# A change to a kernel

A Trainium2 kernel in Tile for eight cores. Each change is traced through the code before it is run; then its result is given, and at the end why.

## The inputs

From the reference program:

~~~python
kernel_name = 'mk_early_fusion_d1_tok_img1024_r4_4831ce'
~~~

The reference program's inputs, by name, type and shape, before any split over the cores:

~~~text
x: bfloat16 [16, 3, 96, 96]
txt: bfloat16 [16, 32, 256]
L0_tok_cls_token: bfloat16 [1, 1, 256]
L0_tok_cls_pos_embedding: bfloat16 [1, 1, 256]
L0_tok_ln1_g: bfloat16 [768]
L0_tok_ln1_b: bfloat16 [768]
L0_tok_W: bfloat16 [768, 256]
L0_tok_bias: bfloat16 [256]
L0_tok_ln2_g: bfloat16 [256]
L0_tok_ln2_b: bfloat16 [256]
L0_attn_wq: bfloat16 [256, 256]
L0_attn_wk: bfloat16 [256, 256]
L0_attn_wv: bfloat16 [256, 256]
L0_ffn_shared_up: bfloat16 [1, 256, 1024]
L0_ffn_shared_down: bfloat16 [1, 1024, 256]
L0_ffn_routed_up: bfloat16 [8, 256, 1024]
L0_ffn_routed_down: bfloat16 [8, 1024, 256]
L0_ffn_router_w: bfloat16 [256, 8]
~~~

## The kernel

This version passes the check below.

~~~python
import numpy as np
import ml_dtypes
from concourse import mybir
from concourse.libnrt import PhysicalAddress
from concourse.replica_groups import get_dma_mask_from_physical, logical_to_physical_core_id
BF = mybir.dt.bfloat16
F32 = mybir.dt.float32
F16 = mybir.dt.float16
ALU = mybir.AluOpType
ACT = mybir.ActivationFunctionType
AX = mybir.AxisListType
EPS = 1e-5
NP_, NT = 72, 66
NTOK = NP_ + NT
def input_shard_spec():
    s = ("core_a", "core_b", "hbm")
    return {"x": (s, None, None, None), "txt": (s, None, None)}
def _consts():
    bf = ml_dtypes.bfloat16
    ppos = np.tile(np.arange(1, 37), 2)
    tpos = np.concatenate([np.tile(np.arange(37, 69), 2), [0, 0]])
    pos = np.concatenate([ppos, tpos]).astype(np.float32)
    i = np.arange(128, dtype=np.float32)
    theta = np.power(np.float32(10000.0), -2.0 * (i - 1.0) / 256).astype(np.float32)
    ang = (pos[:, None] * theta[None, :]).astype(np.float32)
    cos, sin = np.cos(ang).T, np.sin(ang).T
    rope = (np.stack([cos, sin, -sin], 1) / 4.0).reshape(128, 414)
    yy, xx = np.meshgrid(np.arange(6), np.arange(6), indexing="ij")
    omega = np.arange(64, dtype=np.float32) / np.float32(63)
    omega = (1.0 / np.power(np.float32(10000.0), omega)).astype(np.float32)
    y = yy.reshape(-1)[:, None].astype(np.float32) * omega[None]
    x = xx.reshape(-1)[:, None].astype(np.float32) * omega[None]
    pe = np.concatenate([np.sin(x), np.cos(x), np.sin(y), np.cos(y)], 1).astype(np.float32)
    pe2 = np.concatenate([pe, pe], 0)
    pb = np.repeat([0, 1], 36)
    tb = np.concatenate([np.repeat([0, 1], 32), [0, 1]])
    bat = np.concatenate([pb, tb])
    cbb = np.zeros((72, 276), np.float32)
    for r in range(72):
        cbb[r, pb[r] * 69 + ppos[r]] = 1
    for r in range(66):
        cbb[r, 138 + tb[r] * 69 + tpos[r]] = 1
    return rope.astype(np.float16), pe2, cbb.astype(bf)
def kernel(tc, ins, outs):
    nc = tc.nc
    out = outs[0]
    rope_c, pe_c, cbb_c = _consts()
    pe_c = pe_c.astype(np.float16)
    pe_c = np.concatenate([pe_c, -pe_c.astype(np.float32).mean(1, keepdims=True)], 1).astype(np.float16)
    rope_d = nc.inline_tensor(rope_c, name="ropec")
    pe_d = nc.inline_tensor(pe_c, name="pec")
    cbb_d = nc.inline_tensor(cbb_c, name="cbbc")
    V, S, G, T = nc.vector, nc.scalar, nc.gpsimd, nc.tensor
    with tc.sbuf_pool(name="sb", bufs=1) as sb, tc.sbuf_pool(name="hid", bufs=5) as hp, \
            tc.psum_pool(name="ps", bufs=5) as ps, tc.psum_pool(name="pacc", bufs=1) as pacc:
        def bank(name, dt=F32):
            return ps.tile([128, 512 if dt == F32 else 1024], dt, name=name, tag="bank")
        with tc.manual_schedule():
            S.preload_act_table_set("abs_reciprocal_sqrt_and_small")
            XP = slice(64, 112)
            xs = sb.tile([112, 2, 6, 96], BF, name="xs")
            wsb = sb.tile([49, 16, 256], BF, name="wsb")
            idb = sb.tile([128, 128], BF, name="idb")
            msk = sb.tile([112, 16, 3], BF, name="msk")
            cbb = sb.tile([72, 276], BF, name="cbb")
            cf = sb.tile([128, 414], F16, name="cf")
            pe = sb.tile([NP_, 257], F16, name="pe")
            gst = sb.tile([112, 2, 48], BF, name="gst")
            tin = sb.tile([NT, 256], BF, name="tin")
            tps = sb.tile([NT, 256], BF, name="tps")
            wq = sb.tile([128, 2, 256], BF, name="wq")
            wk = sb.tile([128, 2, 256], BF, name="wk")
            wv = sb.tile([128, 2, 256], BF, name="wv")
            g2 = sb.tile([NP_, 256], BF, name="g2")
            b2 = sb.tile([NP_, 256], BF, name="b2")
            rwb = sb.tile([128, 2, 8], BF, name="rwb")
            lrow = sb.tile([100, 72], F16, name="lrow")
            x = ins["x"]
            wview = ins["L0_tok_W"].rearrange("(ph pw c) d -> c ph pw d", ph=16, pw=16, c=3)
            def ldx(e, b, c):
                e.dma_start(out=xs[64 + c * 16:80 + c * 16, b], in_=x[b, c].rearrange("(hp ph) w -> ph hp w", ph=16))
            def ldw(e, c):
                e.dma_start(out=wsb[c * 16:c * 16 + 16], in_=wview[c])
            SP = nc.sync
            def row1(ap):
                return ap.rearrange("(a d) -> a d", a=1)
            dum = sb.tile([128, 512], BF, name="dum")
            V.memset(dum[:], 0.0)
            def ldgb(e, k, nm):
                e.dma_start(out=gst[XP, k], in_=ins[nm].rearrange("(a p f) -> a p f", a=1, p=16).to_broadcast([3, 16, 48]))
            ldgb(G, 0, "L0_tok_ln1_g")
            V.memset(msk[XP], 0.0)
            V.memset(msk[64:80, :, 0], 1.0)
            V.memset(msk[64:96, :, 1], 1.0)
            V.memset(msk[64:80, :, 1], 0.0)
            V.memset(msk[96:112, :, 2], 1.0)
            ldx(G, 1, 2)
            ldw(G, 2)
            ldw(G, 1)
            G.dma_start(out=wsb[48:49, 15, :], in_=row1(ins["L0_tok_bias"]))
            for b, c in ((0, 0), (0, 1), (0, 2), (1, 0), (1, 1)):
                ldx(SP, b, c)
            ldw(SP, 0)
            ldgb(SP, 1, "L0_tok_ln1_b")
            SP.dma_start(out=tin[0:64], in_=ins["txt"].rearrange("b t d -> (b t) d"))
            G.dma_start(out=tin[64:66], in_=ins["L0_tok_cls_token"].rearrange("a b d -> (a b) d").to_broadcast([2, 256]))
            G.dma_start(out=tps[64:66], in_=ins["L0_tok_cls_pos_embedding"].rearrange("a b d -> (a b) d").to_broadcast([2, 256]))
            G.dma_start(out=b2[:], in_=row1(ins["L0_tok_ln2_b"]).to_broadcast([NP_, 256]))
            G.dma_start(out=pe[:], in_=pe_d[:])
            G.memset(idb[:], 0.0)
            G.affine_select(out=idb[:], in_=idb[:], compare_op=ALU.not_equal, fill=1.0, base=0, pattern=[[-1, 128]], channel_multiplier=1)
            G.memset(lrow[:], 0.0)
            G.tensor_copy(out=lrow[0:72], in_=idb[0:72, 0:72])
            G.dma_start(out=rwb[:], in_=ins["L0_ffn_router_w"].rearrange("(c p) e -> p c e", p=128))
            SP.dma_start(out=wq[:], in_=ins["L0_attn_wq"].rearrange("(p r) i -> p r i", r=2))
            SP.dma_start(out=wk[:], in_=ins["L0_attn_wk"].rearrange("(p r) i -> p r i", r=2))
            ups, dns = [], []
            srcs = [(ins["L0_ffn_shared_up"], ins["L0_ffn_shared_down"], 0)]
            srcs += [(ins["L0_ffn_routed_up"], ins["L0_ffn_routed_down"], e) for e in range(8)]
            for i in range(9):
                ups.append(sb.tile([128, 2, 1024], BF, name=f"u{i}"))
                dns.append(sb.tile([128, 8, 256], BF, name=f"d{i}"))
            def ldu(i):
                SP.dma_start(out=ups[i][:], in_=srcs[i][0][srcs[i][2]].rearrange("(c p) f -> p c f", p=128))
            def ldd(i):
                SP.dma_start(out=dns[i][:], in_=srcs[i][1][srcs[i][2]].rearrange("(p c) d -> p c d" if i else "(c p) d -> p c d", c=8))
            SP.dma_start(out=g2[:], in_=row1(ins["L0_tok_ln2_g"]).to_broadcast([NP_, 256]))
            SP.dma_start(out=wv[:], in_=ins["L0_attn_wv"].rearrange("(r p) i -> p r i", r=2))
            ldu(0)
            SP.dma_start(out=cf[:], in_=rope_d[:])
            SP.dma_start(out=cbb[:], in_=cbb_d[:])
            ldu(1)
            for i in range(2, 8):
                ldu(i)
                ldd(i - 2)
            ldd(6)
            ldu(8)
            ldd(7)
            for c0 in (0, 4):
                SP.dma_start(out=dns[8][:, c0:c0 + 4], in_=srcs[8][1][7].rearrange("(p c) d -> p c d", c=8)[:, c0:c0 + 4])
            ones = sb.tile([112, 4], BF, name="ones")
            V.memset(ones[:], 1.0)
            V.memset(xs[0:64], 0.0)
            xsq = sb.tile([112, 72, 16], BF, name="xsq")
            S.copy(out=xsq[0:64], in_=dum[0:64, 0:16].unsqueeze(1).to_broadcast([64, 72, 16]))
            oneh = sb.tile([100, 1], F16, name="oneh")
            V.memset(oneh[:], 0.0)
            V.memset(oneh[96:98], 1.0)
            V.memset(oneh[96:97], 0.0)
            eps_t = sb.tile([128, 1], F32, name="eps_t")
            V.memset(eps_t[:], EPS)
            mab = sb.tile([100, 2], F32, name="mab")
            V.memset(mab[96:100, 0:1], 0.0)
            V.memset(mab[96:97, 0:1], -1.0 / 768)
            V.memset(mab[96:100, 1:2], 1.0)
            V.memset(mab[96:97, 1:2], 0.0)
            xg = sb.tile([49, 16, 100], F16, name="xg")
            V.memset(xg[0:48, :, 72:96], 0.0)
            V.memset(xg[32:49, 15, :], 0.0)
            V.memset(xg[32:49, 15, 97:98], 1.0)
            y = [pacc.tile([128, 512], F32, name=f"y{dc}") for dc in range(2)]
            pfin = pacc.tile([128, 512], F32, name="pfin")
            def warm(k, src=None, n=128):
                a = dum if src is None else src
                for _ in range(k):
                    T.matmul(pfin[:, 0:n], lhsT=a[:, 0:128], rhs=a[:, 0:n], start=True, stop=True)
            warm(6, None, 512)
            pgb = y[1]
            gbs = sb.tile([112, 16], BF, name="gbs")
            xv = xs[:].rearrange("p b h (w q) -> p (b h w) q", q=16)
            pst = bank("pst")
            ps2 = bank("ps2")
            R = slice(96, 100)
            h = {}
            h["T"] = sb.tile([NT, 258], F16, name="hT")
            row = sb.tile([100, 6, 72], F32, name="row")
            gsel = sb.tile([112, 16, 3], BF, name="gsel")
            gv = gst[:].rearrange("p k (w c) -> p k w c", c=3)
            V.tensor_tensor(out=gsel[XP], in0=gv[XP, 0], in1=msk[XP], op=ALU.mult)
            with nc.allow_low_precision(reason="one of the three is not zero"):
                V.tensor_reduce(out=gbs[XP], in_=gsel[XP], axis=AX.X, op=ALU.add)
            V.tensor_copy(out=xg[0:48, :, 96], in_=gbs[XP])
            for b in range(2):
                bs = slice(b * 36, b * 36 + 36)
                V.tensor_tensor(out=xg[0:48, :, bs].rearrange("p q n -> p n q"), in0=xv[XP, bs, :],
                                in1=gbs[XP].unsqueeze(1).to_broadcast([48, 36, 16]), op=ALU.mult)
                S.activation(out=xsq[XP, bs, :], in_=xv[XP, bs, :], func=ACT.Square)
            for b in range(2):
                for dst, src in ((pst, xv), (ps2, xsq)):
                    for q in range(16):
                        T.matmul(dst[R, b * 36:b * 36 + 36], lhsT=ones[:], rhs=src[:, b * 36:b * 36 + 36, q], start=(q == 0), stop=(q == 15))
            S.activation(out=row[R, 1], in_=pst[R, 0:72], func=ACT.Square, scale=1.0 / 768)
            V.tensor_tensor(out=xg[0:48, :, 97:100], in0=gv[XP, 1], in1=msk[XP], op=ALU.mult)
            V.scalar_tensor_tensor(out=row[R, 2], in0=ps2[R, 0:72], scalar=1.0 / 768, in1=row[R, 1], op0=ALU.mult, op1=ALU.subtract)
            V.tensor_scalar(out=row[R, 0], in0=pst[R, 0:72], scalar1=mab[R, 0:1], scalar2=None, op0=ALU.mult)
            S.activation(out=row[R, 3], in_=row[R, 2], func=ACT.Abs_reciprocal_sqrt, bias=eps_t[R], scale=1.0)
            S.copy(out=h["T"][0:64, 0:256], in_=tin[0:64])
            cv = sb.tile([128, 385], BF, name="cv")
            G.memset(cv[:, 0:384], -1.0 / 256)
            G.memset(cv[:, 384:385], 1.0 / 256)
            G.tensor_scalar(out=cv[:, 128:256], in0=idb[:], scalar1=-1.0 / 256, scalar2=None, op0=ALU.add)
            badd = sb.tile([NP_, 256], F32, name="badd")
            G.tensor_tensor(out=badd[:], in0=b2[:], in1=pe[:, 0:256], op=ALU.add)
            rw = sb.tile([128, 2, 8], F32, name="rw")
            resb = sb.tile([69, 2, 256], F32, name="resb")
            idq = sb.tile([69, 69], BF, name="idq")
            h["P"] = sb.tile([NP_, 258], F16, name="hP")
            V.memset(h["T"][:, 256:257], 1.0)
            rope = cf[:, 0:414].rearrange("p (s n) -> p s n", s=3)
            rqk = sb.tile([128, 4, 2, 69], F16, name="rqk")
            vb_ = sb.tile([69, 2, 258], F16, name="vb_")
            V.memset(vb_[:, :, 257:258], 1.0)
            aTb = sb.tile([128, 2, 2, 69], F16, name="aTb")
            def bn(src, n, name):
                st = sb.tile([128, 6], F32, name="st_" + name)
                V.bn_stats(out=st[:n], in_=src)
                return st
            def ag(st, n, out_):
                V.bn_aggr(out=out_, in_=st[:n])
            def rst(n, name, var, bias=None, scale=1.0):
                r = sb.tile([128, 1], F32, name="rs_" + name)
                S.activation(out=r[:n], in_=var, func=ACT.Abs_reciprocal_sqrt,
                             bias=(eps_t[:n] if bias is None else bias), scale=scale)
                return r
            def tr_cen(pt, hx, n, rhs):
                for ic in range(2):
                    o = pt[:, ic * n:(ic + 1) * n]
                    T.matmul(o, lhsT=hx[:, ic * 128:(ic + 1) * 128], rhs=rhs, start=True, stop=False)
                    T.matmul(o, lhsT=hx[:, 257:258].to_broadcast([n, 128]), rhs=rhs, start=False, stop=True)
            def mm_qk(pq, n, cols, qk):
                w = wT["qk"[qk]]
                for s, r_ in enumerate((0, 1, 0)):
                    o = (qk * 3 + s) * n
                    for ic in range(2):
                        T.matmul(pq[:, o:o + n], lhsT=w[:, ic, r_, :], rhs=cols(ic), start=(ic == 0), stop=(ic == 1))
            def rope_mul(pq, n, tab, nm_, step):
                pqv = pq[:, 0:6 * n].rearrange("p (k s m) -> p k s m", k=2, s=3)
                t = sb.tile([128, 2, 2, n], F16, name=f"t{step}{nm_}")
                if step == 0:
                    V.tensor_tensor(out=t[:], in0=pqv[:, :, 0:2], op=ALU.mult,
                                    in1=tab[:, 0, :].unsqueeze(1).unsqueeze(1).to_broadcast([128, 2, 2, n]))
                else:
                    V.tensor_tensor(out=t[:], in0=pqv[:, :, 1:3], op=ALU.mult,
                                    in1=tab[:, 1:3, :].unsqueeze(1).to_broadcast([128, 2, 2, n]))
                return t[:].rearrange("p k s n -> p (k s) n")
            ptw, wT = {}, {}
            def tr_w(nm, w):
                ptw[nm] = bank("pt" + nm, BF)
                for ic in range(2):
                    for r in range(2):
                        T.transpose(ptw[nm][:, (ic * 2 + r) * 128:(ic * 2 + r + 1) * 128], w[:, r, ic * 128:(ic + 1) * 128], idb)
            def cp_w(nm):
                wT[nm] = sb.tile([128, 2, 2, 128], BF, name="wT" + nm)
                S.copy(out=wT[nm][:].rearrange("p a b c -> p (a b c)"), in_=ptw[nm][:, 0:512])
            nb = sb.tile([NP_, 4], F32, name="nb")
            jb = sb.tile([NP_, 256], BF, name="jb")
            pA = [bank("pA"), y[0]]
            kq = lambda q: 49 if q == 15 else 48
            for c in range(2):
                for q in range(16):
                    T.matmul(pA[c][:100, 0:128], lhsT=xg[0:kq(q), q, :], rhs=wsb[0:kq(q), q, c * 128:c * 128 + 128], start=(q == 0), stop=(q == 15))
            V.tensor_tensor(out=h["T"][64:66, 0:256], in0=tin[64:66], in1=tps[64:66], op=ALU.add)
            V.scalar_tensor_tensor(out=row[R, 4], in0=row[R, 2], scalar=EPS, in1=row[R, 3], op0=ALU.add, op1=ALU.mult)
            V.scalar_tensor_tensor(out=lrow[R], in0=row[R, 4], scalar=mab[R, 1:2], in1=row[R, 0], op0=ALU.mult, op1=ALU.add)
            mvT = sb.tile([NT, 2], F32, name="mvT")
            ag(bn(h["T"][:, 0:256], NT, "aT"), NT, mvT[:])
            uc = sb.tile([100, 256], F16, name="uc")
            ucs = sb.tile([100, 2], F16, name="ucs")
            with nc.allow_low_precision(reason="the sums stand beside the sixteen-bit rows they are sums of"):
                for c in range(2):
                    S.activation(out=uc[:, c * 128:c * 128 + 128], in_=pA[c][:100, 0:128], func=ACT.Copy, accum_out=ucs[:, c:c + 1])
                    if c == 0:
                        S.activation(out=jb[:], in_=b2[:], func=ACT.Copy, accum_out=nb[:, 0:1])
            rsT = rst(NT, "aT", mvT[:, 1:2])
            dgT = sb.tile([NT, NT], F16, name="dgT")
            S.activation(out=dgT[:], in_=idb[:NT, :NT], func=ACT.Copy, scale=rsT[:NT])
            pU, pU2 = bank("pU"), y[0]
            def ln2_half(c):
                T.matmul(pU[:72, c * 128:c * 128 + 128], lhsT=lrow[:], rhs=uc[:, c * 128:c * 128 + 128], start=True, stop=True)
            ln2_half(0)
            V.tensor_scalar(out=h["T"][:, 257:258], in0=mvT[:, 0:1], scalar1=-1.0, scalar2=None, op0=ALU.mult)
            tr_w("q", wq)
            ln2_half(1)
            for c in range(2):
                T.matmul(pU[:72, 256:257], lhsT=lrow[:], rhs=ucs[:, c:c + 1], start=(c == 0), stop=(c == 1))
            T.matmul(pU2[:72, 0:256], lhsT=lrow[:], rhs=uc[:], start=True, stop=True)
            T.matmul(pU2[:72, 256:257], lhsT=lrow[:], rhs=oneh[:], start=True, stop=True)
            yy = pU[:72, 0:256]
            tr_w("k", wk)
            pwv = bank("pwv")
            for ic in range(2):
                for r in range(2):
                    T.matmul(pwv[:, ic * 256:(ic + 1) * 256], lhsT=wv[:, r, ic * 128:(ic + 1) * 128],
                             rhs=cv[:, 128 - r * 128:384 - r * 128], start=(r == 0), stop=(r == 1))
            for ic in range(2):
                for r in range(2):
                    T.matmul(pgb[:, 300 + ic:301 + ic], lhsT=wv[:, r, ic * 128:(ic + 1) * 128], rhs=cv[:, 384:385],
                             start=(r == 0), stop=(r == 1))
            patT = bank("patT")
            tr_cen(patT, h["T"], NT, dgT[:])
            mng = sb.tile([72, 3], F32, name="mng")
            ssq = sb.tile([72, 1], F32, name="ssq")
            zz = sb.tile([NP_, 256], F32, name="zz")
            sqs = sb.tile([72, 256], BF, name="sqs")
            S.activation(out=mng[:, 2:3], in_=pU2[:72, 256:257], func=ACT.Square, scale=EPS ** 0.5)
            S.activation(out=sqs[:], in_=pU2[:72, 0:256], func=ACT.Square, accum_out=ssq[:])
            wT["q"] = sb.tile([128, 2, 2, 128], BF, name="wTq")
            V.tensor_copy(out=wT["q"][:].rearrange("p a b c -> p (a b c)"), in_=ptw["q"][:, 0:512])
            V.scalar_tensor_tensor(out=nb[:, 1:2], in0=nb[:, 0:1], scalar=-1.0 / 256, in1=pe[:, 256:257], op0=ALU.mult, op1=ALU.add)
            V.tensor_scalar(out=mng[:, 0:1], in0=pU[:72, 256:257], scalar1=-1.0 / 256, scalar2=None, op0=ALU.mult)
            V.scalar_tensor_tensor(out=mng[:, 1:2], in0=mng[:, 0:1], scalar=mng[:, 0:1], in1=mng[:, 2:3], op0=ALU.mult, op1=ALU.subtract)
            V.scalar_tensor_tensor(out=zz[:], in0=yy, scalar=mng[:, 0:1], in1=g2[:], op0=ALU.add, op1=ALU.mult, accum_out=nb[:, 2:3])
            rs2 = rst(72, "p2", ssq[:], mng[:, 1:2], -1.0 / 256)
            G.tensor_scalar(out=nb[:, 3:4], in0=nb[:, 2:3], scalar1=-1.0 / 256, scalar2=None, op0=ALU.mult)
            idf = sb.tile([128, 128], F32, name="idf")
            G.tensor_copy(out=idf[:], in_=idb[:])
            aTt = sb.tile([128, 2, NT], F16, name="aTt")
            S.copy(out=aTt[:].rearrange("p c n -> p (c n)"), in_=patT[:, 0:2 * NT])
            wvT = sb.tile([128, 2, 257], F16, name="wvT")
            S.copy(out=wvT[:, 0, 0:256], in_=pwv[:, 0:256])
            S.activation(out=h["P"][:, 257:258], in_=nb[:, 3:4], func=ACT.Identity, scale=rs2[:NP_], bias=nb[:, 1:2])
            smP = sb.tile([72, 4], F32, name="smP")
            wT["k"] = sb.tile([128, 2, 2, 128], BF, name="wTk")
            V.tensor_copy(out=wT["k"][:].rearrange("p a b c -> p (a b c)"), in_=ptw["k"][:, 0:512])
            V.scalar_tensor_tensor(out=h["P"][:, 0:256], in0=zz[:], scalar=rs2[:NP_], in1=badd[:], op0=ALU.mult, op1=ALU.add,
                                   accum_out=smP[:, 0:1])
            G.tensor_copy(out=aTb[:, :, :, 37:69], in_=aTt[:, :, 0:64].rearrange("p c (b t) -> p c b t", b=2))
            G.tensor_copy(out=aTb[:, :, :, 0], in_=aTt[:, :, 64:66])
            V.tensor_tensor(out=smP[:, 2:3], in0=smP[:, 0:1], in1=smP[:, 0:1], op=ALU.mult)
            V.tensor_scalar(out=smP[:, 3:4], in0=smP[:, 2:3], scalar1=-1.0 / 65536, scalar2=EPS, op0=ALU.mult, op1=ALU.add)
            sqs2 = sb.tile([72, 256], BF, name="sqs2")
            S.activation(out=sqs2[:], in_=h["P"][:, 0:256], func=ACT.Square, accum_out=smP[:, 1:2])
            warm(1, None, 512)
            pqT = bank("pqT")
            for qk in range(2):
                mm_qk(pqT, NT, lambda ic: aTt[:, ic, :], qk)
            patP = bank("patP")
            tr_cen(patP, h["P"], 72, idb[:72, :72])
            warm(1, None, 512)
            t0 = rope_mul(pqT, NT, rope[:, :, 72:138], "T", 0)
            t1 = rope_mul(pqT, NT, rope[:, :, 72:138], "T", 1)
            S.activation(out=h["P"][:, 256:257], in_=smP[:, 1:2], func=ACT.Abs_reciprocal_sqrt, bias=smP[:, 3:4], scale=1.0 / 256)
            S.copy(out=aTb[:, :, :, 1:37], in_=patP[:, 0:144].rearrange("p (c b t) -> p c b t", c=2, b=2))
            S.copy(out=wvT[:, 1, 0:256], in_=pwv[:, 256:512])
            S.copy(out=wvT[:, :, 256], in_=pgb[:, 300:302])
            S.preload_act_table_set("natural_log_exp_and_others")
            pqP = bank("pqP")
            prs = bank("prs")
            T.matmul(prs[:, 0:72], lhsT=h["P"][:, 256:257].to_broadcast([72, 128]), rhs=idb[:72, :72], start=True, stop=True)
            mm_qk(pqP, 72, lambda ic: aTb[:, ic, :, 1:37], 0)
            mm_qk(pqP, 72, lambda ic: aTb[:, ic, :, 1:37], 1)
            tab = sb.tile([128, 3, 72], F16, name="tab")
            V.tensor_tensor(out=tab[:], in0=rope[:, :, 0:72], in1=prs[:, 0:72].unsqueeze(1).to_broadcast([128, 3, 72]), op=ALU.mult)
            def rope_t(b):
                bs = slice(b * 32, b * 32 + 32)
                G.tensor_tensor(out=rqk[:, :, b, 37:69], in0=t0[:, :, bs], in1=t1[:, :, bs], op=ALU.add)
            rope_t(0)
            G.tensor_tensor(out=rqk[:, :, :, 0], in0=t0[:, :, 64:66], in1=t1[:, :, 64:66], op=ALU.add)
            rope_t(1)
            G.tensor_copy(out=rw[:], in_=rwb[:])
            G.tensor_scalar(out=idq[:], in0=idb[:69, :69], scalar1=1.0 / 64, scalar2=None, op0=ALU.mult)
            pqPv = pqP[:, 0:432].rearrange("p (k s m) -> p k s m", k=2, s=3)
            rp = sb.tile([128, 2, 2, 2, 2, 36], F16, name="rp")
            def rope_p(b, step):
                bs = slice(b * 36, b * 36 + 36)
                if step < 2:
                    tb_ = tab[:, 0:1, bs] if step == 0 else tab[:, 1:3, bs]
                    V.tensor_tensor(out=rp[:, b, step], in0=pqPv[:, :, step:step + 2, bs],
                                    in1=tb_.unsqueeze(1).to_broadcast([128, 2, 2, 36]), op=ALU.mult)
                else:
                    r_ = rp[:, b].rearrange("p z k s n -> p z (k s) n")
                    V.tensor_tensor(out=rqk[:, :, b, 1:37], in0=r_[:, 0], in1=r_[:, 1], op=ALU.add)
            for b, step in ((0, 0), (0, 1), (1, 0), (0, 2), (1, 1), (1, 2)):
                rope_p(b, step)
            hb = sb.tile([69, 2, 256], F32, name="hb")
            hm = sb.tile([69, 2, 2], F32, name="hm")
            for b in range(2):
                o = y[b][:69, 0:258]
                T.matmul(o, lhsT=cbb[:72, b * 69:b * 69 + 69], rhs=h["P"][:], start=True, stop=False)
                T.matmul(o, lhsT=cbb[:66, 138 + b * 69:207 + b * 69], rhs=h["T"][:], start=False, stop=True)
            pv = [bank("pv0"), bank("pv1")]
            for b in range(2):
                for ic in range(2):
                    T.matmul(pv[b][:69, 0:257], lhsT=aTb[:, ic, b, :], rhs=wvT[:, ic], start=(ic == 0), stop=(ic == 1))
            for b in range(2):
                S.copy(out=hm[:, b], in_=y[b][:69, 256:258])
            for b in range(2):
                S.activation(out=vb_[:, b, 0:257], in_=pv[b][:69, 0:257], func=ACT.Copy, scale=hm[:, b, 0:1])
            def center_h(b):
                if b == 1:
                    S.activation(out=hb[:, b], in_=y[b][:69, 0:256], func=ACT.Identity, bias=hm[:, b, 1:2], scale=1.0)
                else:
                    V.tensor_scalar(out=hb[:, b], in0=y[b][:69, 0:256], scalar1=hm[:, b, 1:2], scalar2=None, op0=ALU.add)
            pS, pT, nm, prT, ri, pO, h1, h1t, ph, rsb = ({} for _ in range(10))
            vr = sb.tile([69, 2, 2], F32, name="vr")
            sq0 = sb.tile([69, 256], BF, name="sq0")
            lnv = sb.tile([69, 2], F32, name="lnv")
            mean = sb.tile([69, 4], F32, name="mean")
            a2b = sb.tile([128, 2, NTOK], F16, name="a2b")
            def scores(b):
                pS[b] = bank(f"pS{b}")
                pT[b] = bank(f"pT{b}")
                for s in range(2):
                    T.matmul(pS[b][:69, 0:69], lhsT=rqk[:, s, b, :], rhs=rqk[:, 2 + s, b, :], start=(s == 0), stop=(s == 1))
                for s in range(2):
                    T.matmul(pT[b][:69, 0:69], lhsT=rqk[:, 2 + s, b, :], rhs=rqk[:, s, b, :], start=(s == 0), stop=False)
            def rmax(b):
                nm[b] = sb.tile([69, 1], BF, name=f"nm{b}")
                V.tensor_reduce(out=nm[b][:], in_=pS[b][:69, 0:69], axis=AX.X, op=ALU.max, negate=True)
            def sub_max(b):
                T.matmul(pT[b][:69, 0:69], lhsT=nm[b][:].to_broadcast([69, 69]), rhs=idb[:69, :69], start=False, stop=True)
            def expo(b):
                prT[b] = sb.tile([69, 69], F16, name=f"prT{b}")
                S.activation(out=prT[b][:], in_=pT[b][:69, 0:69], func=ACT.Exp)
            ep2 = sb.tile([69, 2], F32, name="ep2")
            def attend(b):
                pO[b] = bank(f"pO{b}")
                T.matmul(pO[b][:69, 0:258], lhsT=prT[b][:], rhs=vb_[:, b], start=True, stop=True)
            def post_h(b):
                h1[b] = sb.tile([69, 256], F32, name=f"h1{b}")
                V.scalar_tensor_tensor(out=h1[b][:], in0=hb[:, b], scalar=pO[b][:69, 257:258], in1=pO[b][:69, 0:256], op0=ALU.mult, op1=ALU.add)
            msw = sb.tile([69, 2, 2], F32, name="msw")
            def sum_row(b):
                V.tensor_copy(out=msw[:, b], in_=pO[b][:69, 256:258])
            def eps_row(b, sw):
                V.tensor_scalar(out=ep2[:, b:b + 1], in0=sw, scalar1=EPS / 4096, scalar2=sw, op0=ALU.mult, op1=ALU.mult)
            def recip(b):
                ri[b] = sb.tile([69, 1], F32, name=f"ri{b}")
                V.reciprocal(out=ri[b][:], in_=msw[:, b, 1:2])
                V.tensor_tensor(out=mean[:, b:b + 1], in0=msw[:, b, 0:1], in1=ri[b][:], op=ALU.mult)
            def tr_h(b):
                ph[b] = bank(f"ph{b}")
                for ic in range(2):
                    T.transpose(ph[b][:, ic * 69:(ic + 1) * 69], h1[b][:, ic * 128:(ic + 1) * 128], idf[:69, :69])
            def cp_h(b):
                h1t[b] = sb.tile([128, 2, 69], F32, name=f"h1t{b}")
                V.tensor_copy(out=h1t[b][:].rearrange("p c t -> p (c t)"), in_=ph[b][:, 0:138])
            def rstd(b, var, scale):
                rsb[b] = sb.tile([69, 1], F16, name=f"rsb{b}")
                S.activation(out=lnv[:, b:b + 1], in_=var, func=ACT.Ln, bias=ep2[:, b:b + 1], scale=scale)
                S.activation(out=rsb[b][:], in_=lnv[:, b:b + 1], func=ACT.Exp, scale=-0.5)
            def bc_rs(b):
                T.matmul(prb[:, b * 69:b * 69 + 69], lhsT=rsb[b][:].to_broadcast([69, 128]), rhs=idq[:], start=True, stop=True)
            def norm(b):
                V.tensor_tensor(out=a2b[:, :, b * 69:b * 69 + 69], in0=h1t[b][:],
                                in1=prb[:, b * 69:b * 69 + 69].unsqueeze(1).to_broadcast([128, 2, 69]), op=ALU.mult)
            def logits(b):
                for ic in range(2):
                    T.matmul(pl[:69, b * 8:b * 8 + 8], lhsT=h1t[b][:, ic, :], rhs=rw[:, ic, :], start=(ic == 0), stop=(ic == 1))
            scores(0)
            warm(1, None, 256)
            scores(1)
            rmax(0)
            sub_max(0)
            center_h(0)
            rmax(1)
            expo(0)
            center_h(1)
            warm(1, None, 256)
            sub_max(1)
            expo(1)
            attend(0)
            attend(1)
            warm(1, None, 256)
            post_h(0)
            warm(2, None, 512)
            tr_h(0)
            S.activation(out=sq0[:], in_=h1[0][:], func=ACT.Square, accum_out=vr[:, 0, 1:2])
            eps_row(0, pO[0][:69, 257:258])
            post_h(1)
            sum_row(1)
            sum_row(0)
            warm(1, None, 512)
            tr_h(1)
            rstd(0, vr[:, 0, 1:2], 1.0 / 256 / 4096)
            st1 = bn(h1[1][:], 69, "b1")
            cp_h(0)
            eps_row(1, msw[:, 1, 1:2])
            ag(st1, 69, vr[:, 1, :])
            rstd(1, vr[:, 1, 1:2], 1.0 / 4096)
            junk = sb.tile([128, 1], F32, name="junk")
            S.preload_act_table_set("gelu_and_others")
            pl = bank("pl")
            prb = bank("prb")
            bc_rs(0)
            warm(1, None, 512)
            logits(0)
            norm(0)
            cp_h(1)
            for b in range(2):
                recip(b)
            def residual():
                G.tensor_tensor(out=mean[:, 0:2], in0=mean[:, 0:2], in1=hm[:, :, 1], op=ALU.subtract)
                for b in range(2):
                    G.tensor_scalar(out=mean[:, 2 + b:3 + b], in0=rsb[b][:], scalar1=1.0 / 64, scalar2=ri[b][:], op0=ALU.mult, op1=ALU.add)
                for b in range(2):
                    G.tensor_scalar(out=resb[:, b], in0=h1[b][:], scalar1=mean[:, 2 + b:3 + b], scalar2=mean[:, b:b + 1],
                                    op0=ALU.mult, op1=ALU.add)
            gat = sb.tile([69, 2, 8], F16, name="gat")
            def router():
                lg = pl[:69, 0:16].rearrange("p (g e) -> p g e", g=2)
                rhalf = sb.tile([69, 2], F32, name="rhalf")
                for b in range(2):
                    V.tensor_scalar(out=rhalf[:, b:b + 1], in0=rsb[b][:], scalar1=0.5 / 64, scalar2=None, op0=ALU.mult)
                m8 = sb.tile([69, 2, 8], F32, name="m8")
                for gi in range(2):
                    V.max(out=m8[:, gi, :], in_=lg[:, gi, :])
                wk_ = sb.tile([69, 6, 2, 8], F32, name="wk_")
                dl, th, mg, ex, rc = (wk_[:, i] for i in range(5))
                V.tensor_tensor(out=dl, in0=lg, in1=m8[:, :, 0:1].to_broadcast([69, 2, 8]), op=ALU.subtract)
                for gi in range(2):
                    S.activation(out=th[:, gi, :], in_=dl[:, gi, :], func=ACT.Tanh, scale=rhalf[:, gi:gi + 1])
                V.tensor_tensor(out=mg, in0=lg, in1=m8[:, :, 1:2].to_broadcast([69, 2, 8]), op=ALU.is_ge)
                V.tensor_scalar(out=rc, in0=th, scalar1=-1.0, scalar2=1.0, op0=ALU.mult, op1=ALU.add)
                V.reciprocal(out=rc, in_=rc)
                V.scalar_tensor_tensor(out=ex, in0=th, scalar=1.0, in1=rc, op0=ALU.add, op1=ALU.mult)
                es = sb.tile([69, 2], F32, name="es")
                V.tensor_reduce(out=es[:], in_=ex, axis=AX.X, op=ALU.add)
                V.tensor_tensor(out=ex, in0=ex, in1=mg, op=ALU.mult)
                V.reciprocal(out=es[:], in_=es[:])
                V.tensor_tensor(out=gat[:], in0=ex, in1=es[:].unsqueeze(2).to_broadcast([69, 2, 8]), op=ALU.mult)
            gb = sb.tile([128, 8, NTOK], F16, name="gb")
            def gate_bcast():
                for e0 in (0, 3, 6):
                    ne = min(3, 8 - e0)
                    pg = bank("pg")
                    for e in range(ne):
                        for b in range(2):
                            T.matmul(pg[:, e * NTOK + b * 69:e * NTOK + b * 69 + 69], lhsT=gat[:, b, e0 + e:e0 + e + 1].to_broadcast([69, 128]),
                                     rhs=idb[:69, :69], start=True, stop=True)
                    (S.copy if e0 == 3 else V.tensor_copy)(out=gb[:, e0:e0 + ne].rearrange("p a b -> p (a b)"), in_=pg[:, 0:ne * NTOK])
            hids = {}
            pb = {}
            def ucol(i, ic, f):
                return ups[i][:, ic, f * 128:(f + 1) * 128] if i == 0 else ups[i][:, ic, f:1024:8]
            def up_mm(f0, i, c0, c1, fs=(0, 1, 2)):
                for f in fs[:8 - f0]:
                    for ic in range(2):
                        T.matmul(pb[f0][:, f * NTOK + c0:f * NTOK + c1], lhsT=ucol(i, ic, f0 + f), rhs=a2b[:, ic, c0:c1],
                                 start=(ic == 0), stop=(ic == 1))
            def gelu(i, f0):
                nf = min(3, 8 - f0)
                S.activation(out=hids[i][:, f0:f0 + nf, :].rearrange("p a b -> p (a b)"), in_=pb[f0][:, 0:nf * NTOK], func=ACT.Gelu)
            def up(i):
                hids[i] = hp.tile([128, 8, NTOK], F16, name="hid")
                for f0 in (0, 3, 6):
                    pb[f0] = bank("pb")
                    up_mm(f0, i, 0, NTOK)
                    gelu(i, f0)
            def gate_mul(i):
                for f0 in (0, 3, 6):
                    nf = min(3, 8 - f0)
                    hv = hids[i][:, f0:f0 + nf, :]
                    V.tensor_tensor(out=hv, in0=hv, in1=gb[:, i - 1, :].unsqueeze(1).to_broadcast([128, nf, NTOK]), op=ALU.mult)
            yacc = {(0, 0): y[0][:, 0:69], (0, 1): y[0][:, 69:138], (1, 0): y[1][:, 0:69], (1, 1): pfin[:, 0:69]}
            def down_mm(i, b, dc, f):
                T.matmul(yacc[b, dc], lhsT=dns[i][:, f, dc * 128:(dc + 1) * 128], rhs=hids[i][:, f, b * 69:b * 69 + 69],
                         start=(i == 0 and f == 0 and (b, dc) != (0, 1)), stop=((i, f) == (8, 3) and (b, dc) != (0, 0)))
            def down(i):
                for dc in range(2):
                    for f in range(8):
                        for b in range(2):
                            down_mm(i, b, dc, f)
            def down_part(i, b, dc, fs=range(8)):
                for f in fs:
                    down_mm(i, b, dc, f)
            hids[0] = hp.tile([128, 8, NTOK], F16, name="hid")
            for f0 in (0, 3, 6):
                pb[f0] = bank("pb")
                if f0 == 3:
                    up_mm(f0, 0, 0, 69, (0, 1))
                    bc_rs(1)
                    norm(1)
                    up_mm(f0, 0, 0, 69, (2,))
                else:
                    up_mm(f0, 0, 0, 69)
            logits(1)
            for f0 in (0, 3, 6):
                up_mm(f0, 0, 69, NTOK)
                gelu(0, f0)
                if f0 == 3:
                    router()
            up(1)
            residual()
            up(2)
            down(0)
            gate_bcast()
            up(3)
            for i in range(1, 6):
                gate_mul(i)
                down(i)
                if i + 3 <= 7:
                    up(i + 3)
            gate_mul(6)
            gate_mul(7)
            for dc in range(2):
                for b in range(2):
                    down_part(6, b, dc)
                if dc == 0:
                    up(8)
            gate_mul(8)
            ysb = sb.tile([128, 2, 138], F16, name="ysb")
            fin = [sb.tile([69, 256], BF, name=f"fin{b}") for b in range(2)]
            every = [sb.tile([69, 8, 256], BF, name=f"every{b}") for b in range(2)]
            for b in range(2):
                G.memset(every[b][:], 0.0)
            pf = [bank(f"pf{k}") for k in range(4)]
            def tr_out(b, dc, first):
                T.matmul(pf[2 * b + dc][:69, 0:128], lhsT=ysb[:, b, dc * 69:dc * 69 + 69], rhs=idb[:], start=first, stop=not first)
            def direct(b, dc, first):
                for f in range(4, 8):
                    T.matmul(pf[2 * b + dc][:69, 0:128], lhsT=hids[8][:, f, b * 69:b * 69 + 69], rhs=dns[8][:, f, dc * 128:dc * 128 + 128],
                             start=(first and f == 4), stop=(not first and f == 7))
            def add_out(b, dc):
                cs = slice(dc * 128, dc * 128 + 128)
                V.tensor_tensor(out=fin[b][:, cs], in0=pf[2 * b + dc][:69, 0:128], in1=resb[:, b, cs], op=ALU.add)
            half = range(4)
            for dc in range(2):
                down_part(7, 0, dc)
            for dc in range(2):
                down_part(8, 0, dc, half)
            S.copy(out=ysb[:, 0, :], in_=y[0][:, 0:138])
            down_part(7, 1, 1)
            down_part(8, 1, 1, half)
            S.copy(out=ysb[:, 1, 69:138], in_=yacc[1, 1])
            for dc in range(2):
                direct(0, dc, True)
                tr_out(0, dc, False)
                add_out(0, dc)
            down_part(7, 1, 0)
            down_part(8, 1, 0, half)
            S.copy(out=ysb[:, 1, 0:69], in_=yacc[1, 0])
            tr_out(1, 1, True)
            direct(1, 1, False)
            add_out(1, 1)
            direct(1, 0, True)
            tr_out(1, 0, False)
            add_out(1, 0)
        cuts = [(0, 0, 69), (1, 0, 36), (1, 36, 69)]
        with tc.collective(replica_groups=[list(range(8))], shared_outs=[every[0][:], every[1][:]], sems=3) as cc:
            for arm in tc.SwitchCoreId([mybir.EngineType.Pool], n=256):
                me = arm.logical % 8
                src = logical_to_physical_core_id(arm.logical, arm.node_id_4, trn_type="TRN2")
                dst = logical_to_physical_core_id(arm.logical - me, arm.node_id_4, trn_type="TRN2")
                pa = PhysicalAddress.from_phys(dst, node_id=arm.node_id_4)
                mask = get_dma_mask_from_physical(src, dst)
                if me:
                    for k, (b, p0, p1) in enumerate(cuts):
                        cc.remote_dma(every[b][p0:p1, me], fin[b][p0:p1], remote_sem=cc.sems[k], pid=pa.pnc, routing_id=pa.rid,
                                      dma_engine_mask=mask)
                else:
                    cc.wait_entry_barrier(synchronizes=[every[0][:], every[1][:]])
                    n_in = 0
                    for r in range(1, 8):
                        p = logical_to_physical_core_id(arm.logical + r, arm.node_id_4, trn_type="TRN2")
                        n_in += bin(get_dma_mask_from_physical(p, dst)).count("1")
                    for k, (b, p0, p1) in enumerate(cuts):
                        cc.wait_inc(cc.sems[k], n_in, acquire=[every[b][p0:p1]])
        ov = out.rearrange("(r b) t d -> b t r d", b=2)
        for b in range(2):
            (S if b else SP).dma_start(out=ov[b, :, 0], in_=fin[b][:])
        for b, p0, p1 in cuts:
            SP.dma_start(out=ov[b, p0:p1, 1:8], in_=every[b][p0:p1, 1:8])
~~~

## The check

Each version is built for the chip and then run in the instruction-level simulator with its race detector on. The run must end, and the outputs must be finite and agree with the reference within bounds. A version can fail by a data race, a semaphore race, a deadlock, NaN or inf, wrong values, a read of memory that it has not written, or a refusal by the build. The simulator fills memory that was never written with NaN and refuses most reads of bytes that still belong to an earlier tile. Tile gives a tile its slot at its first write; tiles of one tag take their slots in the order in which the code first writes them, while other ready work may be reordered; a deadlock over slots is found when the kernel is built.

## Change 1, to the kernel above

~~~diff
--- before.py
+++ after.py
@@ -136,8 +136,8 @@
             ldd(6)
             ldu(8)
             ldd(7)
-            for c0 in (0, 4):
-                SP.dma_start(out=dns[8][:, c0:c0 + 4], in_=srcs[8][1][7].rearrange("(p c) d -> p c d", c=8)[:, c0:c0 + 4])
+            for c0, c1 in ((0, 4), (4, 6), (6, 8)):
+                SP.dma_start(out=dns[8][:, c0:c1], in_=srcs[8][1][7].rearrange("(p c) d -> p c d", c=8)[:, c0:c1])
             ones = sb.tile([112, 4], BF, name="ones")
             V.memset(ones[:], 1.0)
             V.memset(xs[0:64], 0.0)
@@ -273,7 +273,6 @@
                         S.activation(out=jb[:], in_=b2[:], func=ACT.Copy, accum_out=nb[:, 0:1])
             rsT = rst(NT, "aT", mvT[:, 1:2])
             dgT = sb.tile([NT, NT], F16, name="dgT")
-            S.activation(out=dgT[:], in_=idb[:NT, :NT], func=ACT.Copy, scale=rsT[:NT])
             pU, pU2 = bank("pU"), y[0]
             def ln2_half(c):
                 T.matmul(pU[:72, c * 128:c * 128 + 128], lhsT=lrow[:], rhs=uc[:, c * 128:c * 128 + 128], start=True, stop=True)
@@ -296,6 +295,9 @@
                 for r in range(2):
                     T.matmul(pgb[:, 300 + ic:301 + ic], lhsT=wv[:, r, ic * 128:(ic + 1) * 128], rhs=cv[:, 384:385],
                              start=(r == 0), stop=(r == 1))
+            wT["q"] = sb.tile([128, 2, 2, 128], BF, name="wTq")
+            V.tensor_copy(out=wT["q"][:].rearrange("p a b c -> p (a b c)"), in_=ptw["q"][:, 0:512])
+            V.tensor_scalar(out=dgT[:], in0=idb[:NT, :NT], scalar1=rsT[:NT], scalar2=None, op0=ALU.mult)
             patT = bank("patT")
             tr_cen(patT, h["T"], NT, dgT[:])
             mng = sb.tile([72, 3], F32, name="mng")
@@ -304,8 +306,6 @@
             sqs = sb.tile([72, 256], BF, name="sqs")
             S.activation(out=mng[:, 2:3], in_=pU2[:72, 256:257], func=ACT.Square, scale=EPS ** 0.5)
             S.activation(out=sqs[:], in_=pU2[:72, 0:256], func=ACT.Square, accum_out=ssq[:])
-            wT["q"] = sb.tile([128, 2, 2, 128], BF, name="wTq")
-            V.tensor_copy(out=wT["q"][:].rearrange("p a b c -> p (a b c)"), in_=ptw["q"][:, 0:512])
             V.scalar_tensor_tensor(out=nb[:, 1:2], in0=nb[:, 0:1], scalar=-1.0 / 256, in1=pe[:, 256:257], op0=ALU.mult, op1=ALU.add)
             V.tensor_scalar(out=mng[:, 0:1], in0=pU[:72, 256:257], scalar1=-1.0 / 256, scalar2=None, op0=ALU.mult)
             V.scalar_tensor_tensor(out=mng[:, 1:2], in0=mng[:, 0:1], scalar=mng[:, 0:1], in1=mng[:, 2:3], op0=ALU.mult, op1=ALU.subtract)
@@ -607,8 +607,8 @@
             pf = [bank(f"pf{k}") for k in range(4)]
             def tr_out(b, dc, first):
                 T.matmul(pf[2 * b + dc][:69, 0:128], lhsT=ysb[:, b, dc * 69:dc * 69 + 69], rhs=idb[:], start=first, stop=not first)
-            def direct(b, dc, first):
-                for f in range(4, 8):
+            def direct(b, dc, first, fs=range(4, 8)):
+                for f in fs:
                     T.matmul(pf[2 * b + dc][:69, 0:128], lhsT=hids[8][:, f, b * 69:b * 69 + 69], rhs=dns[8][:, f, dc * 128:dc * 128 + 128],
                              start=(first and f == 4), stop=(not first and f == 7))
             def add_out(b, dc):
@@ -624,7 +624,9 @@
             down_part(8, 1, 1, half)
             S.copy(out=ysb[:, 1, 69:138], in_=yacc[1, 1])
             for dc in range(2):
-                direct(0, dc, True)
+                direct(0, dc, True, (4, 5))
+            for dc in range(2):
+                direct(0, dc, True, (6, 7))
                 tr_out(0, dc, False)
                 add_out(0, dc)
             down_part(7, 1, 0)
~~~

### Trace

1. The diff, hunk by hunk.
 - Hunk 1: the loads of `dns[8]` go from two DMAs (columns 0:4, 4:8) to three (0:4, 4:6, 6:8) on the SP queue.
 - Hunk 2: the ScalarE write of `dgT` (`ACT.Copy` with `scale=rsT[:NT]`) is removed.
 - Hunks 3 and 4: the allocation of `wT["q"]` and its VectorE copy out of `ptw["q"]` move up, ahead of `patT = bank("patT")`. `dgT` is now a VectorE `tensor_scalar` right after that copy. The old copy after `sqs` is deleted.
 - Hunk 5: `direct` gains `fs=range(4, 8)`.
 - Hunk 6: batch 0 now runs `direct(0, dc, True, (4, 5))` for both dc, then `(6, 7)`, `tr_out` and `add_out` per dc. This touches `pf[0]`, `pf[1]` of tag "bank".

2. Hunk 1: is all of `dns[8]` still written once? The tile is `[128, 8, 256]`. The pairs (0,4), (4,6), (6,8) cover indices 0 to 7 with no overlap. For c0=4, c1=6, destination and source are both `[128, 2, 256]` bf16, and each partition's run is 2*256*2 = 1024 contiguous bytes. The source expression `srcs[8][1][7].rearrange("(p c) d -> p c d", c=8)` is sliced with the same bounds. No bytes are shared between the three transfers, so their mutual order is immaterial.

3. Who reads those columns? `down_part(8, ..., half)` reads f 0..3, hence the first DMA. `direct` with (4, 5) reads the second, with (6, 7) the third. `direct(1, dc, ...)` keeps the default and reads the second and third. The Trainium skill says a DMA's data is there only at its full semaphore count and that nothing orders DMAs across engines. Tile places a wait per access on the writer of the bytes, so matmul f=6 waits for the third DMA itself rather than inferring it from the second. No manual semaphore count in the kernel depends on the number of SP loads; `cc.sems` count remote writes only.

4. Hunks 2 to 4: names. `rsT` is made by `rst(NT, "aT", mvT[:, 1:2])`, before the new line. `dgT` is still allocated at its old place. `ptw["q"]` is set in `tr_w("q", wq)`, which precedes the moved copy. `wT` is the dict from `ptw, wT = {}, {}`. `mm_qk` first reads `wT["q"]` at `pqT`, much later. `wT["q"]` is allocated once only, since the old pair of lines is gone.

5. Is the new operand set legal? Output `dgT` is F16 `[66, 66]` in SBUF, in0 is `idb[:66, :66]` bf16 in SBUF, and scalar1 is `rsT[:66]`, an F32 `[66, 1]` pointer scalar. The skill's vector page allows a per-partition pointer scalar at its own dtype. There is one tensor input and everything starts at partition 0, so the cross-quadrant hang condition, which needs two SBUF tensor inputs, is not met. Values: identity times rstd, computed in fp32 and rounded to F16, the same function as Copy with a scale.

6. Can the VectorE order make a cycle? VectorE in order: `ag(... mvT)`, the negated mean into `h["T"][:, 257:258]`, the `wTq` copy, `dgT`, `nb[:, 1:2]`, `mng`.
 - The `wTq` copy waits for PE's `tr_w("q")`. On PE that follows `ln2_half(0)`, which needs `lrow` (VectorE, earlier) and `uc` half 0 (ScalarE).
 - `dgT` waits for `rsT`. ScalarE order is uc c=0, `jb`, uc c=1, `rsT`. Those need `pA`, `b2` and `mvT`, all earlier than the copy.
 - PE then reaches `tr_cen(patT, ...)`, needing `dgT` and column 257. Nothing PE runs before it needs any VectorE work placed after `dgT`.
 The chain is acyclic.

7. What did the ScalarE removal take away? ScalarE now goes from `rsT` to `mng[:, 2:3]`, which waits for `pU2`. PE writes `pU2 = y[0]` after ScalarE has read `pA[1]` into `uc`, so that anti-dependence still comes from the uc activation. No other access relied on the removed line.

8. Bank slots for this phase: first writes by PE run pst, ps2, pA, pU, ptq, ptk, pwv, patT. With five slots, pst..ptq fill them. ptk and pwv need pst and ps2 released (VectorE and ScalarE row work, all earlier). patT needs another, namely `pA`, released by uc c=0. The next one, pqT, needs `ptq` or `pU`. `ptq` is released by the moved copy; `pU` by `zz`. `zz` follows `dgT` on VectorE and needs only `mng`, `g2`, `pU`. No tile's last reader moved behind a tile needing its slot.

9. Does the moved copy collide with PE in one bank? It reads the bank of `ptw["q"]`, while PE is writing pU, pU2, ptk, pwv or pgb, each a different bank; the four transposes into ptq are waited for by the copy. `pgb = y[1]` columns 300:302 are read later by `S.copy(out=wvT[:, :, 256], ...)`, untouched here.

10. Hunks 5 and 6: flags by hand.
 - Batch 0, pass one: dc=0 gives f=4 `start=True`, f=5 `start=False`, into `pf[0]`; dc=1 does the same into `pf[1]`.
 - Pass two: dc=0 f=6 and f=7 have `start=False`, and `stop=(not first and f == 7)` is False. `tr_out(0, 0, False)` adds with `start=False, stop=True`. Then `add_out(0, 0)` reads. dc=1 repeats.
 Does interleaving two open groups break accumulation? The skill's PSUM page warns of one group's first matmul clearing the other's written bits within one bank and quadrant. `pf[0]` and `pf[1]` are separate "bank" tiles of 512 F32 = 2 KiB each, so the clear at dc=1, f=4 leaves `pf[0]` alone.
 - Batch 1: `tr_out(1, 1, True)` starts, then `direct(1, 1, False)` with the default: start False, stop at f=7. `direct(1, 0, True)` starts at f=4. All unchanged.

11. Do the pf slots still come in an achievable order? First writes are pf0, pf1, pf3, pf2 as before; only pf1's now precedes `add_out(0, 0)`. By then the banks `pb` of `up(8)` are drained by `gelu(8, ...)`, which `gate_mul(8)` and so `down_part(8, 0, ...)` already needed. Four pf tiles fit five slots, so pf1 does not wait on pf0's reader.

12. Does `ysb` remain ordered? `S.copy(out=ysb[:, 0, :], ...)` precedes both `tr_out(0, dc, ...)`, which read it; `add_out(0, 0)` on VectorE reads `pf[0]` while PE works in `pf[1]`, a different bank.

13. Weighing: no fault was found. The riskiest new access is the VectorE write of `dgT` ahead of `tr_cen`; it is closed by `rsT = rst(NT, "aT", mvT[:, 1:2])`, whose inputs all come earlier on every queue. Next is the interleaved accumulation, closed by separate banks and `start=(first and f == 4)`. The version is expected to pass.

Verdict before the run: it passes the check (chance of passing: 95 in 100).

### Result

The version passed the check.

## Why change 1 passed

A near version read memory that it had not written, or went out of bounds:

~~~text
concourse.bass_interp.WorkerFailure: Worker process crashed during simulation: 1 (exit code 1), 2 (exit code 1), 3 (exit code 1), 4 (exit code 1), 5 (exit code 1), 6 (exit code 1), 7 (exit code 1), 8 (exit code 1)
Worker 1 raised RuntimeError: Attempt to read data for sbuf tensor dgT_377 (id: 68) accessed memory that's uninitialized
(The other workers' errors are in this exception's `raised`, and on stderr.)
~~~

From that version to this one:

~~~diff
--- before.py
+++ after.py
@@ -296,4 +296,7 @@
                     T.matmul(pgb[:, 300 + ic:301 + ic], lhsT=wv[:, r, ic * 128:(ic + 1) * 128], rhs=cv[:, 384:385],
                              start=(r == 0), stop=(r == 1))
+            wT["q"] = sb.tile([128, 2, 2, 128], BF, name="wTq")
+            V.tensor_copy(out=wT["q"][:].rearrange("p a b c -> p (a b c)"), in_=ptw["q"][:, 0:512])
+            V.tensor_scalar(out=dgT[:], in0=idb[:NT, :NT], scalar1=rsT[:NT], scalar2=None, op0=ALU.mult)
             patT = bank("patT")
             tr_cen(patT, h["T"], NT, dgT[:])
@@ -304,7 +307,4 @@
             S.activation(out=mng[:, 2:3], in_=pU2[:72, 256:257], func=ACT.Square, scale=EPS ** 0.5)
             S.activation(out=sqs[:], in_=pU2[:72, 0:256], func=ACT.Square, accum_out=ssq[:])
-            wT["q"] = sb.tile([128, 2, 2, 128], BF, name="wTq")
-            V.tensor_copy(out=wT["q"][:].rearrange("p a b c -> p (a b c)"), in_=ptw["q"][:, 0:512])
-            V.tensor_scalar(out=dgT[:], in0=idb[:NT, :NT], scalar1=rsT[:NT], scalar2=None, op0=ALU.mult)
             V.scalar_tensor_tensor(out=nb[:, 1:2], in0=nb[:, 0:1], scalar=-1.0 / 256, in1=pe[:, 256:257], op0=ALU.mult, op1=ALU.add)
             V.tensor_scalar(out=mng[:, 0:1], in0=pU[:72, 256:257], scalar1=-1.0 / 256, scalar2=None, op0=ALU.mult)
~~~

The place most easily broken is the first read of `dgT`. The change deletes its only writer, the ScalarE `S.activation(out=dgT[:], ...)`, which stood well ahead of the reader, and puts a VectorE writer in its place. The only printed reader is `tr_cen(patT, h["T"], NT, dgT[:])`, whose matmuls take it as `rhs`. Here `V.tensor_scalar(out=dgT[:], in0=idb[:NT, :NT], scalar1=rsT[:NT], ...)` stands above `patT = bank("patT")` and that call. A write therefore comes before the read in the code, and the read depends on it. `rsT` itself is made earlier still, by `rst(NT, "aT", mvT[:, 1:2])`.

The near version has the same write, but below `sqs` and so below `tr_cen`. Its message names `dgT_377` as uninitialized; the reader it stopped at is likely the first matmul of `tr_cen`. The rule, from the check and the message, is that bytes never written may not be read as a matmul's `rhs`, as here: a later writer gives an earlier reader nothing to wait for.

The split accumulation also holds: `pf[0]` and `pf[1]` are separate 2 KiB banks, and `start=(first and f == 4)` starts each group once. As step 10 has it, a starting matmul clears written bits only within its own bank and the quadrants it writes.

The trace in hindsight. Step 6 decided it, with step 13: `dgT` is written on VectorE before PE reaches `tr_cen(patT, ...)`, and `rsT` and the `wTq` copy wait only for earlier work. Step 13 named this write as the riskiest access, and the near version's message bears that out. No step's conclusion is false, but two give loose reasons. Step 8 says that `pqT` needs the slot of `ptq` or `pU`; `patT` is free by then too, since the matmuls into `pqT` read `aTt`, which `S.copy` makes from `patT`. Step 11 says that `down_part(8, 0, ...)` needed all of `gelu(8, ...)`; with `half` it reads f 0 to 3 only, so it does not wait for the group at f0 = 6. The four `pf` tiles need only four of the five slots, and the last two banks of `up(7)` and the first two of `up(8)` supply them. Recounted: 1024 bytes per partition for two columns of `dns[8]`, eight columns covered once, four `pf` tiles for five slots, and first writes in the order pf0, pf1, pf3, pf2. The pass settles, in the build and the simulator, the open doubts over slot order, the three loads and the interleaved groups. The chip is not run.

To carry over. When a change moves a tile's only writer to another engine, find the first reader in code order and check that the new writer stands above it and that the writer's own operands are made earlier still.
